# A change to a kernel

A Trainium2 kernel in raw Bass. Each change is traced through the code before it is run; then its result is given, and at the end why.

## The inputs

The reference program's inputs, by name, type and shape:

~~~text
x: float32 [64, 128, 128]
ctx_1024: float32 [64, 77, 128]
L0_attn_w_in: float32 [128, 128]
L0_attn_b_in: float32 [128]
L0_attn_conv_w: float32 [128, 128, 3]
L0_attn_conv_b: float32 [128]
L0_attn_A_log: float32 [128, 16]
L0_attn_D: float32 [128]
L0_attn_w_B: float32 [16, 128]
L0_attn_b_B: float32 [16]
L0_attn_w_C: float32 [16, 128]
L0_attn_b_C: float32 [16]
L0_attn_w_d1: float32 [8, 128]
L0_attn_b_d1: float32 [8]
L0_attn_w_d2: float32 [128, 8]
L0_attn_b_d2: float32 [128]
L0_attn_w_out: float32 [128, 128]
L0_attn_b_out: float32 [128]
L0_xattn_Wq: float32 [1024, 128]
L0_xattn_bq: float32 [1024]
L0_xattn_Wkv: float32 [2048, 128]
L0_xattn_bkv: float32 [2048]
L0_xattn_Wo: float32 [128, 1024]
L0_xattn_bo: float32 [128]
L0_ffn_w1: float32 [128, 512]
L0_ffn_b1: float32 [512]
L0_ffn_w2: float32 [512, 128]
L0_ffn_b2: float32 [128]
L1_attn_g1: float32 [128]
L1_attn_Wq: float32 [1024, 128]
L1_attn_Wkv: float32 [128, 128]
L1_attn_Wout: float32 [128, 1024]
L1_attn_g2: float32 [128]
L1_xattn_Wq: float32 [128, 128]
L1_xattn_bq: float32 [128]
L1_xattn_Wk: float32 [128, 128]
L1_xattn_bk: float32 [128]
L1_xattn_Wv: float32 [128, 128]
L1_xattn_bv: float32 [128]
L1_ffn_w1_w: float32 [512, 128]
L1_ffn_w1_s: float32 [512]
L1_ffn_w2_w: float32 [512, 128]
L1_ffn_w2_s: float32 [512]
L1_ffn_h1_w: float32 [512, 512]
L1_ffn_h1_s: float32 [512]
L1_ffn_h2_w: float32 [512, 512]
L1_ffn_h2_s: float32 [512]
L1_ffn_w3_w: float32 [128, 512]
L1_ffn_w3_s: float32 [128]
~~~

## The kernel

This version passes the check below. Parts that the changes do not touch are left out, as marked.

~~~python
from contextlib import ExitStack
import numpy as np
import concourse.bass as bass
from concourse import mybir
F32 = mybir.dt.float32
BF16 = mybir.dt.bfloat16
I32 = mybir.dt.int32
ALU = mybir.AluOpType
ACT = mybir.ActivationFunctionType
AX = mybir.AxisListType.X
BATCH, SEQ, C, CTX = 64, 128, 128, 77
TOK, CTOK = BATCH * SEQ, BATCH * CTX
# ... lines 13 to 17 left out
FC = FF // 128
class Track:
    def __init__(self, nc, ctx, name, steps):
        self.sem = ctx.enter_context(nc.semaphore(name))
        self.steps = steps.split()
        self.turn = 0
    def step(self, name):
        assert self.steps[self.turn] == name, (self.steps[self.turn], name)
        self.turn = (self.turn + 1) % len(self.steps)
        return self.sem, 1
    def at(self, name, r):
        return self.sem, len(self.steps) * r + self.steps.index(name) + 1
def begun(r):
    return not isinstance(r, int) or r >= 0
def at_columns(eng, first, n):
    return bass.ds(first if isinstance(first, int) else eng.snap(first), n)
def wait_all(eng, *marks):
    marks = [(sem, v if isinstance(v, int) else eng.snap(v)) for sem, v in marks]
    for sem, v in marks:
        eng.wait_ge(sem, v)
# ... lines 38 to 47 left out
def ssm_phase(nc, S, W):
    NB = 4
    G = BATCH // NB
    N = NB * SEQ
# ... lines 52 to 55 left out
    with ExitStack() as ctx:
        def sb(name, shape, dt=F32):
            return ctx.enter_context(nc.sbuf_tensor("a_" + name, shape, dt))
        def ps(name, shape=(128, 512), dt=F32):
            return ctx.enter_context(nc.psum_tensor("a_" + name, list(shape), dt))
        def tr(name, steps):
            return Track(nc, ctx, "a_" + name, steps)
        xf = sb("xf", [128, 2, N])
        xt = sb("xt", [128, 2, N])
        xo = sb("xo", [128, 2, N])
        small = sb("small", [128, 16, NB])
        f1 = sb("f1", [128, N])
        f2 = sb("f2", [128, N])
# ... lines 69 to 71 left out
        conv = sb("conv", [128, N])
# ... lines 73 to 85 left out
        t1 = sb("t1", [128, N])
        t2 = sb("t2", [128, N])
        t3 = sb("t3", [128, N])
        decay = [ps("decay0"), ps("decay1")]
        pc = [ps("pc0"), ps("pc1")]
        py = ps("py")
        pf = ps("pf")
# ... lines 93 to 95 left out
        load_t = ctx.enter_context(nc.semaphore("a_load_t"))
        store = ctx.enter_context(nc.semaphore("a_store"))
        stored_b = ctx.enter_context(nc.semaphore("a_stored_b"))
# ... lines 99 to 105 stand in the diff
        exp_t = tr("exp", "decay")
        pec = tr("pec", "c")
        pey = tr("pey", "y")
# ... lines 109 to 112 left out
        st = tr("st", "sq ln rstd sq2 ln2 rstd2")
        pet = tr("pet", "center var out var2")
        def b4(ap):
            return ap.rearrange("p (b l) -> p b l", b=NB)
        def over(ap):
            return ap.unsqueeze(2).to_broadcast([128, NB, SEQ])
        def unit(g, p, k, lag, main, tail):
            if k >= lag:
                return (g, p, k - lag, SLOTS * g + k - lag) if main else None
            return (g - 1, 1 - p, k - lag + SLOTS, SLOTS * g + k - lag) if tail else None
# ... lines 123 to 127 left out
        with nc.Block() as block:
# ... lines 129 to 162 left out
            def _(pool):
                gp = nc.gpsimd
# ... lines 165 to 187 left out
                def step(g, p, front, main, tail):
                    q = 1 - p
                    for k in range(SLOTS):
                        if main:
                            r = SLOTS * g + k
                            if k == 0:
                                pool.wait_ge(*gf.at("u", g))
                            pool.wait_ge(spread[k % 4], 16 * (4 * g + k // 4 + 1))
                            if begun(r - 4):
                                pool.wait_ge(*vs.at("scan", r - 4))
                            gp.tensor_tensor(bx[:, k % 4, :], bcopy[:, k % 4, :], drive_u[:, p, :],
                                             ALU.mult).then_inc(*bxt.step("bx"))
                        if tail and k == 4:
                            pool.wait_ge(*vt.at("y", g - 1))
                            gp.tensor_tensor(t1[:], t1[:], gate[:, q, :], ALU.mult).then_inc(*gt.step("gated"))
                        lead(front_pool, g, p, k, front)
# ... lines 204 to 207 left out
            def _(pe):
                mm = nc.tensor.matmul
                def sum_y(g, p, k, main, tail):
                    if u := unit(g, p, k, 4, main, tail):
                        gu, _, j, r = u
                        pe.wait_ge(*vs.at("prod", r))
                        if j == 0 and begun(gu - 1):
                            pe.wait_ge(*vt.at("y", gu - 1))
                        mm(py[:], S["ident"][:], prod[:, j % 4, :], start=j == 0, stop=j == SLOTS - 1
                           ).then_inc(*pey.step("y"))
                def step(g, p, front, main, tail):
                    q = 1 - p
                    for k in range(SLOTS):
                        if u := unit(g, p, k, 1, main, tail):
                            gu, pu, j, r = u
                            if j == 0:
                                pe.wait_ge(*gf.at("lo", gu))
                            if begun(r - 2):
                                pe.wait_ge(*vs.at("prod", r - 2))
                            mm(pc[j % 2][:], S["sel"][:, STATES + j, :], bc3[:, pu, :], start=True, stop=True
                               ).then_inc(*pec.step("c"))
                        sum_y(g, p, k, main, tail)
                        if tail:
                            tail_pe(k, g - 1, q)
                        lead(front_pe, g, p, k, front)
                def front_pe(k, g, q):
                    if k == 0:
                        pe.wait_ge(*vf.at("sum", g))
                        if begun(g - 1):
                            pe.wait_ge(*sf.at("relu", g - 1))
# ... lines 238 to 244 stand in the diff
                        pe.wait_ge(*sf.at("rstd", g))
                        mm(pf[:], W["w_in"], f1[:], start=True, stop=True).then_inc(*pef.step("h"))
                    if k == 6:
                        pe.wait_ge(*sf.at("h", g))
                        mm(b4(pf[:]), W["conv"][:, 0, :], hpad[:, :, 0:SEQ], start=True, stop=False)
                    if k == 7:
                        for t in (1, 2):
                            op = mm(b4(pf[:]), W["conv"][:, t, :], hpad[:, :, t:t + SEQ], start=False, stop=t == 2)
                        op.then_inc(*pef.step("conv"))
                    if k == 13:
                        pe.wait_ge(*gf.at("silu", g))
                        pe.wait_ge(*sf.at("e2", g))
                        pe.wait_ge(*sf.at("conv", g))
# ... lines 258 to 260 left out
                        mm(pf[:], S["w_delta"][:], hs[:, q, :], start=True, stop=True).then_inc(*pef.step("z"))
                def tail_pe(k, g, q):
                    if k == 6:
# ... lines 264 to 266 left out
                        mm(pt[:], S["center"][:], t1[:], start=True, stop=True).then_inc(*pet.step("center"))
                    if k == 7:
                        pe.wait_ge(*st.at("sq", g))
                        mm(pv[:], S["mean"][:], t2[:], start=True, stop=True).then_inc(*pet.step("var"))
                    if k == 10:
                        pe.wait_ge(*vt.at("norm", g))
                        pe.wait_ge(load_t, 16 * g + 16)
                        mm(pt[:], S["center2"][:], xt[:, q, :], start=True, stop=False)
                        mm(pt[:], S["cw_out"][:], t1[:], start=False, stop=True).then_inc(*pet.step("out"))
                    if k == 12:
# ... lines 277 to 279 left out
                        mm(pv[:], S["mean"][:], t2[:], start=True, stop=True).then_inc(*pet.step("var2"))
# ... lines 281 to 284 left out
            def _(act):
                A = nc.scalar.activation
                act.wait_ge(*zero.at("hpad", 0))
                nc.scalar.preload_act_table_set("natural_log_exp_and_others")
                def front_act(k, g, q):
                    if k == 1:
# ... lines 291 to 297 stand in the diff
                        act.wait_ge(*sf.at("lnv", g))
                        A(small[:, 3, :], small[:, 2, :], ACT.Exp, scale=-0.5).then_inc(*sf.step("rstd"))
                    if k == 5:
# ... lines 301 to 303 left out
                        for b in range(NB):
                            op = A(h0[:, b, :], b4(pf[:])[:, b, :], ACT.Identity, scale=small[:, 3, b:b + 1],
                                   bias=W["b_in"])
# ... lines 307 to 318 stand in the diff
                    if k == 11:
                        act.wait_ge(*gf.at("cz", g))
                        A(f1[:], zc[:], ACT.Exp, scale=-1.0).then_inc(*sf.step("e1"))
                        act.wait_ge(*sf.at("e1", g))
                        A(f1[:], f1[:], ACT.Ln, bias=1.0).then_inc(*sf.step("ln1"))
                        act.wait_ge(*sf.at("ln1", g))
                        A(f1[:], f1[:], ACT.Exp, scale=-1.0).then_inc(*sf.step("sg1"))
                    if k == 12:
                        act.wait_ge(*vf.at("clip", g))
                        A(sig[:], pf[:], ACT.Exp, scale=-1.0).then_inc(*sf.step("e2"))
                        act.wait_ge(*sf.at("e2", g))
                        A(sig[:], sig[:], ACT.Ln, bias=1.0).then_inc(*sf.step("ln2"))
                        act.wait_ge(*sf.at("ln2", g))
                        A(sig[:], sig[:], ACT.Exp, scale=-1.0).then_inc(*sf.step("sg2"))
                    if k == 13:
# ... lines 334 to 337 left out
                        A(bcf[:], pv[0:96, :], ACT.Identity, bias=W["b_bc"]).then_inc(*sf.step("bc"))
                        if begun(g - 2):
                            act.wait_ge(*pec.at("c", SLOTS * (g - 1) - 1))
                        A(bc3[:, q, :], pv[0:96, :], ACT.Identity, bias=W["b_bc"]).then_inc(*sf.step("hi"))
                    if k == 14:
                        act.wait_ge(*pef.at("z", g))
                        A(f2[:], pf[:], ACT.Abs, bias=S["b_delta"]).then_inc(*sf.step("absz"))
                        act.wait_ge(*sf.at("absz", g))
                        A(f2[:], f2[:], ACT.Exp, scale=-1.0).then_inc(*sf.step("ez"))
# ... lines 347 to 369 left out
                def step(g, p, front, main, tail):
                    for k in range(SLOTS):
# ... lines 372 to 383 left out
                        if main and k == 12:
# ... lines 385 to 387 left out
                            act.dma_start(xt[:, p, :], xin[:, here]).then_inc(load_t, 16)
# ... lines 389 to 400 left out
            def _(dve):
# ... lines 402 to 405 left out
                def front_dve(k, g, q):
                    if k == 0:
                        dve.wait_ge(load, 16 * g + 16)
                        V.tensor_reduce(small[:, 0, :], b4(xf[:, q, :]), AX, ALU.add).then_inc(*vf.step("sum"))
                    if k == 1:
                        dve.wait_ge(*pef.at("mean", g))
                        if begun(g - 1):
# ... lines 413 to 430 stand in the diff
                        dve.wait_ge(*pey.at("y", SLOTS * g + SLOTS - 1))
                        SC(out=t1[:], in0=hs[:, q, :], scalar=W["D"], in1=py[:], op0=ALU.mult, op1=ALU.add
                           ).then_inc(*vt.step("y"))
                    if k == 9:
                        dve.wait_ge(*st.at("rstd", g))
                        V.tensor_tensor(t1[:], pt[:], t3[:], ALU.mult).then_inc(*vt.step("norm"))
                    if k == 15:
# ... lines 438 to 440 left out
                        SC(out=xo[:, q, :], in0=pt[:], scalar=S["c_bout"], in1=t3[:], op0=ALU.add,
                           op1=ALU.mult).then_inc(*vt.step("out"))
                def step(g, p, front, main, tail):
                    for k in range(SLOTS):
                        if tail and k == 4:
                            tail_dve(k, g - 1, 1 - p)
                        if u := unit(g, p, k, 2, main, tail):
                            _, _, j, r = u
                            dve.wait_ge(*exp_t.at("decay", r))
                            dve.wait_ge(*bxt.at("bx", r))
                            V.tensor_tensor_scan(state[:, j % 2, :], decay[j % 2][:], bx[:, j % 4, :],
                                                 0.0, ALU.mult, ALU.add).then_inc(*vs.step("scan"))
                            dve.wait_ge(*vs.at("scan", r))
                            dve.wait_ge(*pec.at("c", r))
                            if begun(r - 4):
                                dve.wait_ge(*pey.at("y", r - 4))
                            V.tensor_tensor(prod[:, j % 4, :], state[:, j % 2, :], pc[j % 2][:], ALU.mult
                                            ).then_inc(*vs.step("prod"))
                        if tail and k != 4:
                            tail_dve(k, g - 1, 1 - p)
                        lead(front_dve, g, p, k, front)
# ... lines 462 to 464 left out
def prepare_phase(nc, S, W):
    with ExitStack() as ctx:
        def ps(name):
            return ctx.enter_context(nc.psum_tensor("p_" + name, [128, 512], F32))
# ... lines 469 to 534 left out
                V.tensor_scalar(cs3[:], S["center"], W["s3"], None, ALU.mult).then_inc(*vmade.step("cs3"))
# ... lines 536 to 567 left out
def cross_phase(nc, S, W):
    NB = 2
    G = BATCH // NB
    N = NB * SEQ
# ... lines 572 to 577 left out
    with ExitStack() as ctx:
        def sb(name, shape, dt=F32):
            return ctx.enter_context(nc.sbuf_tensor("b_" + name, shape, dt))
        def ps(name, width=512):
            return ctx.enter_context(nc.psum_tensor("b_" + name, [128, width], F32))
        def tr(name, steps):
            return Track(nc, ctx, "b_" + name, steps)
        xf = sb("xf", [128, 2, N])
        cf = sb("cf", [128, 2, NC])
        xt = sb("xt", [128, 2, N])
# ... lines 588 to 599 left out
        t1 = sb("t1", [128, N])
        t2 = sb("t2", [128, N])
# ... lines 602 to 605 left out
        py = ps("py")
# ... lines 607 to 610 left out
        load_t = ctx.enter_context(nc.semaphore("b_load_t"))
# ... lines 612 to 622 left out
        vsum = tr("vsum", "sum inv")
# ... lines 624 to 627 left out
        peo = tr("peo", "out var")
        so = tr("so", "sq ln rstd")
        vo = tr("vo", "sum out")
# ... lines 631 to 636 left out
        def unit(g, p, d, lag, main, tail):
            if d >= lag:
                return (g, p, d - lag, SLOTS * g + d - lag) if main else None
            return (g - 1, 1 - p, d - lag + SLOTS, SLOTS * g + d - lag) if tail else None
        with nc.Block() as block:
# ... lines 642 to 672 left out
            def _(pool):
                gp = nc.gpsimd
                gp.memset(ones[:], 1.0).then_inc(*one.step("ones"))
                pool.wait_ge(*one.at("ones", 0))
                def step(g, p, front, main, tail):
                    q = 1 - p
                    for d in range(SLOTS):
                        if u := unit(g, p, d, 0, main, tail):
                            _, _, j, r = u
                            pool.wait_ge(*vsum.at("inv", r))
                            if begun(r - 2):
                                pool.wait_ge(*pet.at("t", r - 2))
                            gp.tensor_tensor(heads(pn[:, j % 2, :]), heads(e[:, j % 2, :]), over(inv[:, j % 2, :], CTX),
                                             ALU.mult).then_inc(*pnt.step("n"))
                        if front and d == 1:
                            pool.wait_ge(load, 16 * g + 32)
                            if begun(g - 1):
                                pool.wait_ge(*pes.at("s", SLOTS * g - 1))
                            gp.tensor_tensor(xs[:, q, :], xf[:, q, :], ones[:], ALU.add).then_inc(*xst.step("x"))
# ... lines 692 to 820 left out
            def _(dve):
                V = nc.vector
                def step(g, p, front, main, tail):
                    q = 1 - p
                    for d in range(SLOTS):
                        if u := unit(g, p, d, 0, main, tail):
# ... lines 827 to 833 left out
                            V.tensor_tensor(e[:, j % 2, :].rearrange("p (i h k) -> p i h k", i=2, k=CTX), banks(pscore[:]),
                                            both.unsqueeze(3).to_broadcast([128, 2, QH, CTX]),
                                            ALU.subtract).then_inc(*vmax.step("sub"))
                        if u := unit(g, p, d, 2, main, tail):
                            gu, pu, j, r = u
                            b, c = j // 2, QH * (j % 2)
                            dve.wait_ge(*pea.at("a", r))
                            V.tensor_tensor(attn[:, pu, c:c + QH, SEQ * b:SEQ * (b + 1)],
                                            pattn[:].rearrange("p (i t) -> p i t", i=QH),
                                            over(W["bv"][:, c:c + QH], SEQ), ALU.add).then_inc(*vatt.step("attn"))
                        if tail and d == 2:
                            dve.wait_ge(*peo.at("out", g - 1))
                            dve.wait_ge(load_t, 16 * g)
                            V.scalar_tensor_tensor(out=t1[:], in0=pout[:, 0:N], scalar=S["c_bo"][:, 0:1], in1=xt[:, q, :],
                                                   op0=ALU.add, op1=ALU.add).then_inc(*vo.step("sum"))
                        if u := unit(g, p, d, 0, main, tail):
                            _, _, j, r = u
                            dve.wait_ge(*expt.at("e", r))
                            V.tensor_reduce(total[:, j % 2, :], heads(e[:, j % 2, :]), AX, ALU.add
                                            ).then_inc(*vsum.step("sum"))
                            dve.wait_ge(*vsum.at("sum", r))
                            V.reciprocal(inv[:, j % 2, :], total[:, j % 2, :]).then_inc(*vsum.step("inv"))
                        if tail and d == 3:
# ... lines 857 to 859 left out
                            V.tensor_tensor(xo[:, q, :], t1[:], t3[:], ALU.mult).then_inc(*vo.step("out"))
                drive(dve, G, step)
def gelu_phase(nc, S, W):
    NB = 4
    G = BATCH // NB
# ... lines 865 to 870 stand in the diff
            return ctx.enter_context(nc.sbuf_tensor("c_" + name, shape, dt))
        def ps(name):
            return ctx.enter_context(nc.psum_tensor("c_" + name, [128, 512], F32))
        def tr(name, steps):
            return Track(nc, ctx, "c_" + name, steps)
        xf = sb("xf", [128, 2, N])
        xt = sb("xt", [128, 2, N])
        xo = sb("xo", [128, 2, N])
        hb = sb("hb", [128, 2, N])
        left = sb("left", [128, 2, N])
        frac = sb("frac", [128, 4, N])
        gl = sb("gl", [128, 4, N])
        ones = sb("ones", [96, N], BF16)
        offset = sb("offset", [128, 1])
# ... lines 885 to 891 stand in the diff
        ph = [ps("ph0"), ps("ph1")]
        po = [ps("po0"), ps("po1")]
        pc = ps("pc")
        pv = ps("pv")
        pg = [ps("pg0"), ps("pg1")]
        load = ctx.enter_context(nc.semaphore("c_load"))
        load_t = ctx.enter_context(nc.semaphore("c_load_t"))
        store = ctx.enter_context(nc.semaphore("c_store"))
        set_up = tr("set_up", "left right offset ones")
# ... lines 901 to 908 stand in the diff
        pe2 = tr("pe2", "o")
        so = tr("so", "sq ln rstd")
        vo = tr("vo", "out")
        vobround = tr("vobround", "o")
        vsum = tr("vsum", "s")
        peo = tr("peo", "center var")
        def unit(g, k, lag, main, tail):
            if k >= lag:
                return (g, k - lag, FC * g + k - lag) if main else None
            return (g - 1, k - lag + FC, FC * g + k - lag) if tail else None
# ... lines 919 to 930 left out
        with nc.Block() as block:
            @block.sync
            def _(sp):
# ... lines 934 to 941 stand in the diff
                        if begun(g - 1):
                            wait_all(sp, peh.at("h", FC * g - 1), (load, 16 * g + 16))
                        else:
                            sp.wait_ge(load, 16 * g + 16)
                        sp.dma_start(xf[:, 1 - p, :], xres[:, ahead]).then_inc(load, 16)
                    if late:
                        done = at_columns(sp, (g - 2) * N, N)
                        sp.wait_ge(*vo.at("out", g - 2))
                        sp.dma_start(xres[:, done], xo[:, p, :]).then_inc(store, 16)
# ... lines 951 to 953 left out
            @block.gpsimd
            def _(pool):
# ... lines 956 to 971 stand in the diff
                                             ).then_inc(*padd.step("y"))
                drive3(pool, step)
            @block.tensor
            def _(pe):
                mm = nc.tensor.matmul
# ... lines 977 to 982 stand in the diff
                                pe.wait_ge(load, 16 * g + 16)
                            if begun(r - 2):
                                pe.wait_ge(*fixed.at("x", r - 2))
# ... lines 986 to 1005 stand in the diff
            def _(act):
                A = nc.scalar.activation
                nc.scalar.preload_act_table_set("gelu_and_others")
# ... lines 1009 to 1020 stand in the diff
                            act.wait_ge(*vfix.at("left", r))
                            if begun(r - 4):
                                act.wait_ge(*padd.at("y", r - 4))
                            A(gl[:, j, :], left[:, j % 2, :], ACT.Gelu, bias=at_left[:]).then_inc(*knots.step("left"))
                            if begun(r - 2):
# ... lines 1026 to 1035 stand in the diff
                            act.wait_ge(*so.at("ln", g - 2))
                            A(t3[:], t3[:], ACT.Exp, scale=-0.5).then_inc(*so.step("rstd"))
                            nc.scalar.preload_act_table_set("gelu_and_others")
                drive3(act, step)
            @block.vector
            def _(dve):
                V = nc.vector
                V.memset(at_left[:], -FINE).then_inc(*set_up.step("left"))
                V.memset(at_right[:], 0.25 - FINE).then_inc(*set_up.step("right"))
                V.memset(offset[:], FINE).then_inc(*set_up.step("offset"))
                V.memset(ones[:], 1.0).then_inc(*set_up.step("ones"))
                def step(g, p, main, tail, late):
# ... lines 1048 to 1088 stand in the diff
    G = BATCH // NB
    N = NB * SEQ
    SLOTS = 8
# ... lines 1092 to 1096 left out
    with ExitStack() as ctx:
        def sb(name, shape, dt=F32):
            return ctx.enter_context(nc.sbuf_tensor("d_" + name, shape, dt))
        def ps(name, width=512):
            return ctx.enter_context(nc.psum_tensor("d_" + name, [128, width], F32))
        def tr(name, steps):
            return Track(nc, ctx, "d_" + name, steps)
        xf = sb("xf", [128, 2, N])
        xt = sb("xt", [128, 2, N])
# ... lines 1106 to 1109 left out
        sq = sb("sq", [128, 2, 2 * N])
# ... lines 1111 to 1120 left out
        t1 = sb("t1", [128, N])
        t2 = sb("t2", [128, N])
# ... lines 1123 to 1130 left out
        load_t = ctx.enter_context(nc.semaphore("d_load_t"))
# ... lines 1132 to 1134 left out
        sf = tr("sf", "sq ln rstd")
        vf = tr("vf", "xn v")
# ... lines 1137 to 1148 left out
        peo = tr("peo", "out0 out1 var center var2")
        so = tr("so", "sq ln rstd sq2 ln2 rstd2")
        vo = tr("vo", "norm sum out")
# ... lines 1152 to 1154 left out
        def piece(table, g, p, k, front, main):
# ... lines 1156 to 1158 left out
            gu, pu = (g + 1, 1 - p) if ahead else (g, p)
# ... lines 1160 to 1168 left out
        with nc.Block() as block:
            @block.sync
            def _(sp):
                def step(g, p, front, main, tail):
                    q = 1 - p
                    if main:
                        here = at_columns(sp, g * N, N)
                        if begun(g - 1):
                            if begun(g - 2):
                                both = [(load_t, 16 * g), vo.at("sum", g - 2)]
                                wait_all(sp, *(both if p == 0 else reversed(both)))
                            else:
                                sp.wait_ge(load_t, 16 * g)
                        sp.dma_start(xt[:, p, :], xres[:, here]).then_inc(load_t, 16)
                    if front and not (isinstance(g, int) and g + 2 >= G):
                        ahead = at_columns(sp, (g + 2) * N, N)
                        if begun(g):
                            wait_all(sp, (load, 16 * g + 32), vf.at("xn", g))
                        else:
                            sp.wait_ge(load, 16)
                        sp.dma_start(xf[:, p, :], xres[:, ahead]).then_inc(load, 16)
                    if tail:
                        back = at_columns(sp, (g - 1) * N, N)
                        sp.wait_ge(*vo.at("out", g - 1))
                        sp.dma_start(xres[:, back], xo[:, q, :]).then_inc(store, 16)
# ... lines 1194 to 1197 left out
            def _(pool):
                gp = nc.gpsimd
# ... lines 1200 to 1206 left out
                def step(g, p, front, main, tail):
                    for j in range(UNITS):
                        if main:
                            r = UNITS * g + j
                            for odd in range(2):
                                pool.wait_ge(*ext.at(f"e{odd}", r))
                                half = pr[:, j % 2, odd, :].rearrange("p (i t) -> p i t", i=QP)
                                gp.tensor_tensor(half, half, keep[:].unsqueeze(1).to_broadcast([128, QP, SEQ]), ALU.mult
                                                 ).then_inc(*gmt.step(f"m{odd}"))
# ... lines 1216 to 1388 left out
            def _(dve):
                V = nc.vector
                SC = V.scalar_tensor_tensor
                def step(g, p, front, main, tail):
                    q = 1 - p
                    for k in range(SLOTS):
                        if u := piece(UNIT, g, p, k, front, main):
                            gu, pu, i, r, bank = u
# ... lines 1397 to 1415 left out
                        if u := piece(LENGTH, g, p, k, front, main):
                            gu, pu, i, r, bank = u
# ... lines 1418 to 1422 left out
                        if u := summed(g, p, k, main, tail):
                            gu, pu, j, r = u
# ... lines 1425 to 1436 left out
                            V.tensor_tensor(t1[:], t1[:], xt[:, q, :], ALU.add).then_inc(*vo.step("sum"))
# ... lines 1438 to 1443 left out
def single_phase(nc, S, W):
    NB = 4
    G = BATCH // NB
    N = NB * SEQ
    NC = NB * CTX
    xres = S["x"]
    with ExitStack() as ctx:
        def sb(name, shape, dt=F32):
            return ctx.enter_context(nc.sbuf_tensor("e_" + name, shape, dt))
        def ps(name):
            return ctx.enter_context(nc.psum_tensor("e_" + name, [128, 512], F32))
        def tr(name, steps):
            return Track(nc, ctx, "e_" + name, steps)
        xf = sb("xf", [128, 2, N])
        cf = sb("cf", [128, 2, NC])
        xt = sb("xt", [128, 2, N])
# ... lines 1460 to 1466 left out
        small = sb("small", [128, 3, NB])
        t1 = sb("t1", [128, N])
        t2 = sb("t2", [128, N])
# ... lines 1470 to 1475 left out
        po = ps("po")
# ... lines 1477 to 1479 left out
        load_t = ctx.enter_context(nc.semaphore("e_load_t"))
        store = ctx.enter_context(nc.semaphore("e_store"))
        pef = tr("pef", "q k v")
        sf = tr("sf", "q k")
        vf = tr("vf", "v")
# ... lines 1485 to 1488 left out
        peo = tr("peo", "out var")
        so = tr("so", "sq ln rstd")
        vo = tr("vo", "sum out")
# ... lines 1492 to 1571 left out
                def step(g, p, front, main, tail):
                    if main:
                        pool.wait_ge(*vm.at("inv", g))
                        if begun(g - 1):
                            pool.wait_ge(*pem.at("t", g - 1))
                        nc.gpsimd.tensor_tensor(heads(pn[:]), heads(e[:]), over(small[:, 2, :]), ALU.mult
                                                ).then_inc(*gm.step("n"))
# ... lines 1579 to 1583 left out
                def step(g, p, front, main, tail):
                    q = 1 - p
                    if tail:
                        act.wait_ge(*vo.at("sum", g - 1))
                        A(t2[:], t1[:], ACT.Square).then_inc(*so.step("sq"))
                    if main:
                        act.wait_ge(*vm.at("sub", g))
                        A(e[:], e[:], ACT.Exp, scale=C ** -0.5).then_inc(*sm.step("e"))
                    if front:
                        act.wait_ge(*pef.at("q", g + 1))
                        A(qt[:, q, :], pq[:], ACT.Identity, bias=W["xbq"]).then_inc(*sf.step("q"))
                        act.wait_ge(*pef.at("k", g + 1))
                        A(kt[:, q, :], pk[:, 0:NC], ACT.Identity, bias=W["xbk"]).then_inc(*sf.step("k"))
                    if tail:
                        act.wait_ge(*peo.at("var", g - 1))
                        A(t3[:], pv[:], ACT.Ln, bias=S["eps"]).then_inc(*so.step("ln"))
                        act.wait_ge(*so.at("ln", g - 1))
                        A(t3[:], t3[:], ACT.Exp, scale=-0.5).then_inc(*so.step("rstd"))
                    if main:
                        act.wait_ge(*pem.at("t", g))
                        A(pt_sb[:, p, :], ptr[0:CTX, :], ACT.Copy).then_inc(*sm.step("p"))
# ... lines 1605 to 1624 left out
                        V.tensor_tensor(heads(e[:]), scores, over(small[:, 0, :]), ALU.subtract).then_inc(*vm.step("sub"))
                        dve.wait_ge(*sm.at("e", g))
                        V.tensor_reduce(small[:, 1, :], heads(e[:]), AX, ALU.add).then_inc(*vm.step("sum"))
# ... lines 1628 to 1638 left out
def ffn_phase(nc, S, W):
    NB = 4
    G = BATCH // NB
    N = NB * SEQ
    SLOTS = 2 * FC
    xres = S["x"]
    with ExitStack() as ctx:
        def sb(name, shape, dt=F32):
            return ctx.enter_context(nc.sbuf_tensor("f_" + name, shape, dt))
        def ps(name):
            return ctx.enter_context(nc.psum_tensor("f_" + name, [128, 512], F32))
        def tr(name, steps):
            return Track(nc, ctx, "f_" + name, steps)
        xf = sb("xf", [128, 2, N])
        xt = sb("xt", [128, 2, N])
# ... lines 1654 to 1656 left out
        hb = sb("hb", [128, FC, N])
        hc = sb("hc", [128, FC, N])
        t1 = sb("t1", [128, N])
        t2 = sb("t2", [128, N])
# ... lines 1661 to 1663 left out
        po = ps("po")
# ... lines 1665 to 1668 left out
        load_t = ctx.enter_context(nc.semaphore("f_load_t"))
        store = ctx.enter_context(nc.semaphore("f_store"))
        pef = tr("pef", "ab")
        sf = tr("sf", "tanh")
        vf = tr("vf", "half prod")
        pem = tr("pem", "h")
        sm = tr("sm", "gelu")
        peo = tr("peo", "out var")
        so = tr("so", "sq ln rstd")
        vo = tr("vo", "sum out")
# ... lines 1679 to 1797 left out
                            V.tensor_tensor(t1[:], po[:], xt[:, q, :], ALU.add).then_inc(*vo.step("sum"))
# ... lines 1799 to 1805 left out
def setup_phase(nc, S, A, L):
    with ExitStack() as ctx:
# ... lines 1808 to 1813 left out
        po = ctx.enter_context(nc.psum_tensor("s_po", [128, 512], F32))
# ... lines 1815 to 1818 left out
        W = S["W"]
# ... lines 1820 to 1835 left out
                nc.tensor.matmul(po[:, 0:128], wo[:], S["center"][:], start=True, stop=True)
                nc.tensor.matmul(po[:, 128:129], S["center"][:], W["b_out"], start=True, stop=True
                                 ).then_inc(*made.step("p"))
# ... lines 1839 to 1869 left out
    at, out = 0, {}
# ... lines 1871 to 1877 left out
        def sb(name, shape, dt=F32):
            return ctx.enter_context(nc.sbuf_tensor(name, shape, dt))
        S, W = {}, {}
# ... lines 1881 to 1920 left out
def kernel(**inputs):
# ... lines 1922 to 1925 left out
    I = {k: _np.asarray(v) for k, v in inputs.items()}
# ... lines 1927 to 1941 left out
    wb = dict(wq=chunks(I["L0_xattn_Wq"]), bq=col(I["L0_xattn_bq"], PAIRS),
# ... lines 1943 to 1950 left out
              f1=I["L1_ffn_w1_w"].T, f2=I["L1_ffn_w2_w"].T, s1=col(I["L1_ffn_w1_s"], FC), s2=col(I["L1_ffn_w2_s"], FC),
# ... lines 1952 to 1956 left out
    center = one - f(1 / 128)
    consts = dict(ident=one, mean=_np.full((128, 128), 1 / 128, f), mean_all=_np.full((128, 128), 1 / 16384, f),
                  center=center, center2=2 * center, pair=_np.kron(_np.eye(2, dtype=f), _np.ones((64, 64), f)),
# ... lines 1960 to 1965 left out
    given, A = {}, {}
# ... lines 1967 to 1969 left out
        A[name] = nc.dram_tensor("in_" + name, a.shape, _mybir.dt.from_np(a.dtype), kind="ExternalInput").ap()
# ... lines 1971 to 1974 left out
~~~

## The check

Each version is built for the chip and then run in the instruction-level simulator with its race detector on. The run must end, and the outputs must be finite and agree with the reference within bounds. A version can fail by a data race, a semaphore race, a deadlock, NaN or inf, wrong values, a read of memory that it has not written, or a refusal by the build. The simulator fills memory that was never written with NaN and refuses most reads of bytes that still belong to an earlier tile.

## Change 1, to the kernel above

~~~diff
--- before.py
+++ after.py
@@ -99,7 +99,7 @@
         spread = [ctx.enter_context(nc.semaphore(f"a_spread{i}")) for i in range(4)]
         zero = tr("zero", "hpad")
         dzero = tr("dzero", "decay0 decay1")
-        vf = tr("vf", "sum sub ssum csum csub cssum clip")
+        vf = tr("vf", "sum sub csub clip")
         sf = tr("sf", "sq lnv rstd h conv csq clnv crstd e1 ln1 sg1 e2 ln2 sg2 bc hi absz ez lz relu mid")
         pef = tr("pef", "mean var h conv bc z")
         gf = tr("gf", "cz silu gate r1 lo delta u")
@@ -238,7 +238,7 @@
                         mm(pf[:, 0:NB], S["mean_all"][:], small[:, 0, :], start=True, stop=True
                            ).then_inc(*pef.step("mean"))
                     if k == 3:
-                        pe.wait_ge(*vf.at("ssum", g))
+                        pe.wait_ge(*sf.at("sq", g))
                         mm(pf[:, 0:NB], S["mean_all"][:], small[:, 1, :], start=True, stop=True
                            ).then_inc(*pef.step("var"))
                     if k == 5:
@@ -291,7 +291,9 @@
                         act.wait_ge(*vf.at("sub", g))
                         if begun(g - 1):
                             act.wait_ge(*gf.at("delta", g - 1))
-                        A(f2[:], f1[:], ACT.Square).then_inc(*sf.step("sq"))
+                        for b in range(NB):
+                            op = A(b4(f2[:])[:, b, :], b4(f1[:])[:, b, :], ACT.Square, accum_out=small[:, 1, b:b + 1])
+                        op.then_inc(*sf.step("sq"))
                     if k == 3:
                         act.wait_ge(*pef.at("var", g))
                         A(small[:, 2, :], pf[:, 0:NB], ACT.Ln, bias=S["eps"]).then_inc(*sf.step("lnv"))
@@ -307,12 +309,17 @@
                         op.then_inc(*sf.step("h"))
                     if k == 7:
                         act.wait_ge(*pef.at("conv", g))
-                        A(conv[:], pf[:], ACT.Identity, bias=W["conv_b"]).then_inc(*sf.step("conv"))
+                        for b in range(NB):
+                            op = A(b4(conv[:])[:, b, :], b4(pf[:])[:, b, :], ACT.Identity, bias=W["conv_b"],
+                                   accum_out=small[:, 4, b:b + 1])
+                        op.then_inc(*sf.step("conv"))
                     if k == 9:
                         act.wait_ge(*vf.at("csub", g))
-                        A(f2[:], f1[:], ACT.Square).then_inc(*sf.step("csq"))
+                        for b in range(NB):
+                            op = A(b4(f2[:])[:, b, :], b4(f1[:])[:, b, :], ACT.Square, accum_out=small[:, 5, b:b + 1])
+                        op.then_inc(*sf.step("csq"))
                     if k == 10:
-                        act.wait_ge(*vf.at("cssum", g))
+                        act.wait_ge(*sf.at("csq", g))
                         A(small[:, 6, :], small[:, 5, :], ACT.Ln, scale=1.0 / SEQ, bias=S["eps"]).then_inc(*sf.step("clnv"))
                         act.wait_ge(*sf.at("clnv", g))
                         A(small[:, 7, :], small[:, 6, :], ACT.Exp, scale=-0.5).then_inc(*sf.step("crstd"))
@@ -413,18 +420,11 @@
                             dve.wait_ge(*gf.at("silu", g - 1))
                         V.tensor_tensor(b4(f1[:]), b4(xf[:, q, :]), over(pf[:, 0:NB]), ALU.subtract
                                         ).then_inc(*vf.step("sub"))
-                    if k == 2:
-                        dve.wait_ge(*sf.at("sq", g))
-                        V.tensor_reduce(small[:, 1, :], b4(f2[:]), AX, ALU.add).then_inc(*vf.step("ssum"))
                     if k == 9:
                         dve.wait_ge(*sf.at("conv", g))
-                        V.tensor_reduce(small[:, 4, :], b4(conv[:]), AX, ALU.add).then_inc(*vf.step("csum"))
-                        dve.wait_ge(*vf.at("csum", g))
                         SC(out=b4(f1[:]), in0=over(small[:, 4, :]), scalar=-1.0 / SEQ, in1=b4(conv[:]),
                            op0=ALU.mult, op1=ALU.add).then_inc(*vf.step("csub"))
                     if k == 10:
-                        dve.wait_ge(*sf.at("csq", g))
-                        V.tensor_reduce(small[:, 5, :], b4(f2[:]), AX, ALU.add).then_inc(*vf.step("cssum"))
                         V.tensor_scalar(b4(pf[:]), h0, -40.0, None, ALU.max).then_inc(*vf.step("clip"))
                 def tail_dve(k, g, q):
                     if k == 4:
@@ -865,6 +865,8 @@
     N = NB * SEQ
     FINE = 1.5 * 2 ** 23 / 256
     KNOTS = 64
+    QUARTERS = 1.5 * 2 ** 23 / 64
+    QUARTERS_BITS = 0x48400000
     xres = S["x"]
     with ExitStack() as ctx:
         def sb(name, shape, dt=F32):
@@ -885,7 +887,6 @@
         y = sb("y", [128, 2, N])
         at_left = sb("at_left", [128, 1])
         at_right = sb("at_right", [128, 1])
-        ob = sb("ob", [128, N])
         t1 = sb("t1", [128, N])
         t2 = sb("t2", [128, N])
         t3 = sb("t3", [128, N])
@@ -901,8 +902,7 @@
         peh = tr("peh", "h")
         knots = tr("knots", "left right")
         fixed = tr("fixed", "x")
-        vfix = tr("vfix", "left")
-        pfrac = tr("pfrac", "f")
+        vfix = tr("vfix", "left f")
         vslope = tr("vslope", "d t")
         padd = tr("padd", "y")
         vround = tr("vround", "y")
@@ -934,8 +934,10 @@
                 def step(g, p, main, tail, late):
                     if tail:
                         back = at_columns(sp, (g - 1) * N, N)
-                        if begun(g - 2):
-                            sp.wait_ge(*vsum.at("s", g - 2))
+                        if begun(g - 3):
+                            wait_all(sp, vsum.at("s", g - 3), (load_t, 16 * (g - 1)))
+                        elif begun(g - 2):
+                            sp.wait_ge(load_t, 16 * (g - 1))
                         sp.dma_start(xt[:, 1 - p, :], xres[:, back]).then_inc(load_t, 16)
                     if main and not (isinstance(g, int) and g + 1 >= G):
                         ahead = at_columns(sp, (g + 1) * N, N)
@@ -956,16 +958,11 @@
                 gp = nc.gpsimd
                 def step(g, p, main, tail, late):
                     for k in range(FC):
-                        if u := unit(g, k, 1, main, tail):
-                            _, j, r = u
-                            pool.wait_ge(*vfix.at("left", r))
-                            if begun(r - 4):
-                                pool.wait_ge(*padd.at("y", r - 4))
-                            gp.tensor_tensor(frac[:, j, :], hb[:, j % 2, :], left[:, j % 2, :], ALU.subtract
-                                             ).then_inc(*pfrac.step("f"))
-                        if u := unit(g, k, 2, main, tail):
+                        if u := unit(g, k, 3, main, tail):
                             _, j, r = u
                             pool.wait_ge(*vslope.at("t", r))
+                            if begun(r - 1):
+                                pool.wait_ge(*vround.at("y", r - 1))
                             if begun(r - 2):
                                 pool.wait_ge(*pe2.at("o", r - 2))
                             gp.tensor_tensor(y[:, j % 2, :], frac[:, j, :], gl[:, j, :], ALU.add
@@ -977,6 +974,11 @@
                 pe.wait_ge(*set_up.at("ones", 0))
                 def step(g, p, main, tail, late):
                     for k in range(FC):
+                        if late and k == 1:
+                            pe.wait_ge(*vsum.at("s", g - 2))
+                            if begun(g - 3):
+                                pe.wait_ge(*vo.at("out", g - 3))
+                            mm(pc[:], S["center"], t1[:], start=True, stop=True).then_inc(*peo.step("center"))
                         if u := unit(g, k, 0, main, tail):
                             _, j, r = u
                             if j == 0:
@@ -986,20 +988,15 @@
                             mm(ph[j % 2][:], W["w1"][:, 128 * j:128 * (j + 1)], xf[:, p, :], start=True, stop=False)
                             mm(ph[j % 2][:], S["b1"][:, 128 * j:128 * (j + 1)], ones[:], start=False, stop=True
                                ).then_inc(*peh.step("h"))
-                        if late and k == 0:
-                            pe.wait_ge(*vsum.at("s", g - 2))
-                            pe.wait_ge(vo.sem, g - 2) if begun(g - 3) else None
-                            mm(pc[:], S["center"], t1[:], start=True, stop=True).then_inc(*peo.step("center"))
                         if late and k == 1:
                             pe.wait_ge(*so.at("sq", g - 2))
                             mm(pv[:], S["mean"], t2[:], start=True, stop=True).then_inc(*peo.step("var"))
-                        if u := unit(g, k, 3, main, tail):
+                        if u := unit(g, k, 4, main, tail):
                             gu, j, r = u
-                            pu = p if k >= 3 else 1 - p
                             pe.wait_ge(*vround.at("y", r))
                             if j == 0 and begun(gu - 2):
-                                pe.wait_ge(*vobround.at("o", gu - 2))
-                            mm(po[pu][:], W["w2"][:, 128 * j:128 * (j + 1)], y[:, j % 2, :], start=j == 0,
+                                pe.wait_ge(*vsum.at("s", gu - 2))
+                            mm(po[1 - p][:], W["w2"][:, 128 * j:128 * (j + 1)], y[:, j % 2, :], start=j == 0,
                                stop=j == FC - 1).then_inc(*pe2.step("o"))
                 drive3(pe, step)
             @block.scalar
@@ -1009,12 +1006,14 @@
                 act.wait_ge(*set_up.at("offset", 0))
                 def step(g, p, main, tail, late):
                     for k in range(FC):
+                        if late and k == 1:
+                            act.wait_ge(*peo.at("center", g - 2))
+                            A(t2[:], pc[:], ACT.Square).then_inc(*so.step("sq"))
                         if u := unit(g, k, 0, main, tail):
                             _, j, r = u
                             act.wait_ge(*peh.at("h", r))
                             if begun(r - 2):
-                                act.wait_ge(*pfrac.at("f", r - 2))
-                                act.wait_ge(*vfix.at("left", r - 2))
+                                act.wait_ge(*vfix.at("f", r - 2))
                             A(hb[:, j % 2, :], ph[j % 2][:], ACT.Identity, bias=offset[:]).then_inc(*fixed.step("x"))
                         if u := unit(g, k, 1, main, tail):
                             _, j, r = u
@@ -1026,10 +1025,7 @@
                                 act.wait_ge(*vslope.at("t", r - 2))
                             A(pg[j % 2][:], left[:, j % 2, :], ACT.Gelu, bias=at_right[:]
                               ).then_inc(*knots.step("right"))
-                        if late and k == 0:
-                            act.wait_ge(*peo.at("center", g - 2))
-                            A(t2[:], pc[:], ACT.Square).then_inc(*so.step("sq"))
-                        if late and k == 2:
+                        if late and k == 1:
                             nc.scalar.preload_act_table_set("natural_log_exp_and_others")
                             act.wait_ge(*peo.at("var", g - 2))
                             A(t3[:], pv[:], ACT.Ln, bias=S["eps"]).then_inc(*so.step("ln"))
@@ -1048,41 +1044,45 @@
                     for k in range(FC):
                         if u := unit(g, k, 3, main, tail):
                             _, j, r = u
-                            dve.wait_ge(*padd.at("y", r))
-                            V.tensor_scalar(y[:, j % 2, :], y[:, j % 2, :], FINE, FINE, ALU.add, ALU.subtract
-                                            ).then_inc(*vround.step("y"))
-                        if u := unit(g, k, 2, main, tail):
-                            _, j, r = u
                             dve.wait_ge(*knots.at("right", r))
                             V.tensor_tensor(pg[j % 2][:], pg[j % 2][:], gl[:, j, :], ALU.subtract
                                             ).then_inc(*vslope.step("d"))
-                            dve.wait_ge(*pfrac.at("f", r))
+                            dve.wait_ge(*vfix.at("f", r))
                             dve.wait_ge(*vslope.at("d", r))
-                            V.scalar_tensor_tensor(out=frac[:, j, :], in0=frac[:, j, :], scalar=4.0,
-                                                   in1=pg[j % 2][:], op0=ALU.mult, op1=ALU.mult
+                            V.scalar_tensor_tensor(out=frac[:, j, :], in0=frac[:, j, :], scalar=QUARTERS,
+                                                   in1=pg[j % 2][:], op0=ALU.subtract, op1=ALU.mult
                                                    ).then_inc(*vslope.step("t"))
-                        if u := unit(g, k, 0, main, tail):
+                        if late and k == 0:
+                            dve.wait_ge(*pe2.at("o", FC * (g - 1) - 1))
+                            V.tensor_scalar(po[p][:], po[p][:], W["b2"], FINE, ALU.add, ALU.add
+                                            ).then_inc(*vobround.step("o"))
+                            dve.wait_ge(*vobround.at("o", g - 2))
+                            dve.wait_ge(load_t, 16 * (g - 1))
+                            if begun(g - 3):
+                                dve.wait_ge(*peo.at("center", g - 3))
+                            V.scalar_tensor_tensor(out=t1[:], in0=po[p][:], scalar=FINE, in1=xt[:, p, :],
+                                                   op0=ALU.subtract, op1=ALU.add).then_inc(*vsum.step("s"))
+                        if u := unit(g, k, 1, main, tail):
                             _, j, r = u
                             dve.wait_ge(*fixed.at("x", r))
                             if begun(r - 2):
                                 dve.wait_ge(*knots.at("right", r - 2))
                             V.tensor_scalar(left[:, j % 2, :].bitcast(I32), hb[:, j % 2, :].bitcast(I32), -KNOTS, None,
                                             ALU.bitwise_and).then_inc(*vfix.step("left"))
+                            if begun(r - 4):
+                                dve.wait_ge(*padd.at("y", r - 4))
+                            V.tensor_scalar(frac[:, j, :].bitcast(I32), hb[:, j % 2, :].bitcast(I32), KNOTS - 1,
+                                            QUARTERS_BITS, ALU.bitwise_and, ALU.bitwise_or).then_inc(*vfix.step("f"))
+                        if u := unit(g, k, 4, main, tail):
+                            _, j, r = u
+                            dve.wait_ge(*padd.at("y", r))
+                            V.tensor_scalar(y[:, j % 2, :], y[:, j % 2, :], FINE, FINE, ALU.add, ALU.subtract
+                                            ).then_inc(*vround.step("y"))
                         if late and k == 3:
                             dve.wait_ge(*so.at("rstd", g - 2))
                             if begun(g - 3):
                                 dve.wait_ge(store, 16 * (g - 2))
                             V.tensor_tensor(xo[:, p, :], pc[:], t3[:], ALU.mult).then_inc(*vo.step("out"))
-                        if tail and k == 3:
-                            dve.wait_ge(*pe2.at("o", FC * g - 1))
-                            V.tensor_scalar(ob[:], po[1 - p][:], W["b2"], FINE, ALU.add, ALU.add
-                                            ).then_inc(*vobround.step("o"))
-                            dve.wait_ge(*vobround.at("o", g - 1))
-                            dve.wait_ge(load_t, 16 * g)
-                            if begun(g - 2):
-                                dve.wait_ge(*peo.at("center", g - 2))
-                            V.scalar_tensor_tensor(out=t1[:], in0=ob[:], scalar=FINE, in1=xt[:, 1 - p, :],
-                                                   op0=ALU.subtract, op1=ALU.add).then_inc(*vsum.step("s"))
                 drive3(dve, step)
 def causal_phase(nc, S, W):
     NB = 2
~~~

### Trace

1. The diff, in order.
   - ssm: `vf` shrinks to four steps, `sum sub csub clip`.
   - PE at k 3 waits on `sf` `sq` instead of `ssum`.
   - ACT `sq`, `conv` and `csq` become four per-batch activations with `accum_out` into `small[:, 1]`, `small[:, 4]` and `small[:, 5]`. ACT `clnv` waits on `csq`.
   - DVE loses three reduces and their waits.
   - gelu: constants `QUARTERS` and `QUARTERS_BITS` arrive and `ob` goes. `vfix` becomes `left f` and `pfrac` goes.
   - The `xt` load has new waits. Pool keeps only the add, at lag 3. PE moves center to k 1 and w2 to lag 4 into `po[1 - p]`. ACT moves Square and Ln to k 1. DVE is reordered and rounds in place in `po`.

2. ssm counts. The printed DVE order is sum (k 0), sub (k 1), csub (k 9), clip (k 10), which is the new `vf` string. For g=0 the values are 1, 2, 3, 4, and for g=5 they are 21 to 24. Printed users name only these four. Lines left out could name another step, but nothing printed shows it.

3. Is the statistic complete when PE reads it? `op.then_inc(*sf.step("sq"))` sits on the b=3 activation. The Trainium skill's PSUM page states that ScalarE's queue is strict FIFO, so b=0..2 are ahead of it. `small[:, 1, b:b + 1]` is [128,1] fp32, and the four columns are all written before `sq` fires. The ScalarE page lists an accumulator output, and the tables page says that it adds along the free dim. The skill does not spell out the builder's reset between instructions; each instruction names its own output column, the ordinary use of `accum_out`.

4. Overwrites of those columns.
   - Column 1 was read by PE `var` of g-1, and ACT waited on `pef.at("var", g-1)` before `lnv` in the previous front.
   - Column 4 was read by DVE csub of g-1, on which ACT waited before `csq`.
   - Column 5 was read by ACT's own `clnv`, on which it waited.
   None of the three columns is left open.

5. Waits that vanished with the reduces. PE's `var` overwrites `pf[:, 0:NB]`, which DVE sub reads. The `sq` ops follow `act.wait_ge(*vf.at("sub", g))`, so `sq` implies sub. DVE csub overwrites `f1`, read by Square and the h matmul; `sf.at("conv", g)` follows `sq`, and conv follows h through `hpad` and `pef`. DVE clip writes `pf` without the `csq` wait. Its last reader there is the ACT conv group, on whose last op DVE waited at k 9, and PE's z waits on `e2`. Does `f2` suffer? Its squares now have no reader. Absz comes after the `csq` wait, and the `delta` wait before Square stays.

6. Values in ssm. The conv sum is taken after the bias, as the reduce of `conv` was. `clnv` still divides by SEQ and `mean_all` is unchanged, so only summation order shifts.

7. gelu bit arithmetic. FINE is 49152 with a spacing of 1/256, so the low six bits of `hb` count 256ths inside a quarter. `QUARTERS_BITS` 0x48400000 has exponent 144, which is 2^17 times 1.5 = 196608, equal to `QUARTERS` = 12582912/64. Its spacing is 1/64. Low bits 37 give 196608 + 37/64, and the subtraction gives 37/64 exactly, the old 4 × 37/256. The DVE operands page says bitwise ops pass raw bits, with immediates as raw patterns. Both immediates also fit an int32. Everything is int32 in SBUF, so the operands are legal.

8. `vfix` values: left of r is 2r+1 and f is 2r+2. The two follow each other on one FIFO engine, so increments stay ordered. ACT overwrites `hb` after `f` of r-2, hence after both readers. `left` waits on `knots.right` of r-2. `frac` waits on `padd` of r-4, its last reader, and `vslope` `t` waits on `f`.

9. Slot-by-slot cycle test, writing s = 4g + k. DVE runs slope s-3, left and f s-1, round s-4. ACT runs fixed s and knots s-1. Pool runs add s-3. PE runs h s and w2 s-4. Slope s-3 needs knots from ACT slot s-2. Left s-1 needs fixed from ACT slot s-1. Knots s-1 need left s-1 and `t` s-3, both in DVE slot s. Pool s-3 needs `t` (DVE slot s), round s-4 (DVE slot s) and `pe2` s-5 (PE slot s-1). Round s-4 needs `padd` s-4 from Pool slot s-1. For s=20, Pool adds 17 after round 16, which needs only add 16. No edge points forward. For the first trips, r=0 to 3 skip the unborn waits.

10. The late chain at step g. DVE k 0 waits for `pe2` unit 4(g-1)-1, issued by PE in step g-1 at k 3. PE center at k 1 precedes its h, and ACT Square precedes fixed at k 1. PE var follows h, and Ln comes last in ACT k 1. Center therefore needs only DVE slot 0, var needs Square, and out comes in DVE k 3. At g=G+1 the unit calls give None once both flags are false, and DVE waits for unit 4G-1, the last.

11. `po` banks. Group g-1 goes to `po[1 - p]`, while DVE works on group g-2 in `po[p]`: the other bank. Reuse waits on `vsum` of gu-2, which follows the in-place rounding. Those in-place writes are fp32, legal in PSUM, and the sum has one PSUM input. `pc` waits on `vo` of g-3, which equals the old literal g-2. `t1` waits on center g-3. `t2` is safe because ACT earlier awaited var of g-3, and `t3` follows that `vo` wait.

12. `load_t`: could two loads share the count? Step g loads group g-1 as load number g, after `16 * (g - 1)` has arrived. DVE in step g waits on that same value for group g-2, so it is unambiguous. `xt[1 - p]` held group g-3, released by `vsum` of g-3. At g=1 there are no waits, and at g=2 only 16.

13. Pool and PE on `y`: the add waits on `pe2` r-2, round on `padd` r, w2 on round r. `ob` has no remaining printed use, so space falls.

14. The riskiest new access is the in-place `po[p]` rounding beside PE's accumulation, closed by `pe2.at("o", FC * (g - 1) - 1)` and `vsum.at("s", gu - 2)`. The remaining doubt is accumulator handling and the omitted lines. No printed fault stands, so a pass is expected.

Verdict before the run: it passes the check (chance of passing: 83 in 100).

### Result

The version passed the check. It also gave the right result on a Trainium2 chip.

## Why change 1 passed

A near version failed with a semaphore race:

~~~text
SemaphoreRace: DVE (I-7512) waits for semaphore $155 c_load_t >= 16, which can be met by SP (I-6429) (incremented it to 16) and also by SP (I-6433) (incremented it to 32): on hardware the wait may pass after either.
~~~

From that version to this one:

~~~diff
--- before.py
+++ after.py
@@ -936,5 +936,7 @@
                         back = at_columns(sp, (g - 1) * N, N)
                         if begun(g - 3):
-                            sp.wait_ge(*vsum.at("s", g - 3))
+                            wait_all(sp, vsum.at("s", g - 3), (load_t, 16 * (g - 1)))
+                        elif begun(g - 2):
+                            sp.wait_ge(load_t, 16 * (g - 1))
                         sp.dma_start(xt[:, 1 - p, :], xres[:, back]).then_inc(load_t, 16)
                     if main and not (isinstance(g, int) and g + 1 >= G):
~~~

The near version broke at the gelu `xt` loads, which all share `load_t`. SP's step g issues load number g for group g-1. DVE's `late` block in step g waits `dve.wait_ge(load_t, 16 * (g - 1))`, one load behind.

The old kernel held load g behind `vsum.at("s", g - 2)`. That sum came after DVE's wait for 16·(g-1), so load g-1 had landed first.

The change lags the sum by one step, so SP now waits on `vsum.at("s", g - 3)`. That frees the `xt` slot but implies only 16·(g-2). The near version stopped there. At g=2 it had no wait at all, so loads 1 and 2 could be in flight together, and DVE's wait for 16 could be met by either. The message says this: `c_load_t >= 16`, met by SP I-6429 (to 16) and SP I-6433 (to 32).

The differing lines add `(load_t, 16 * (g - 1))` for later steps and `elif begun(g - 2): sp.wait_ge(load_t, 16 * (g - 1))`, which is 16 at g=2. At g=1 no earlier load on `load_t` is in flight.

The deciding rule is in the message and on the Trainium skill's DMA page: two DMAs in flight must not share one semaphore while a wait that counts only the earlier one is still open, because early engine completions of the later one can fill the count.

The trace in hindsight. Step 12 decided it: load g is issued "after `16 * (g - 1)` has arrived", with "At g=1 there are no waits, and at g=2 only 16". The near version lacks exactly those waits. Step 14 named the `po[p]` rounding as riskiest; the near run shows that the load count was a fragile place.

Step 10 overstates: "Center therefore needs only DVE slot 0". PE also waits on `vo.at("out", g - 3)`, from DVE's k 3 one step earlier; step 11 has that wait, and nothing closes into a cycle.

Step 2 rested partly on left-out lines for `vf` users, and step 3 left the builder's accumulator reset open. The pass and the chip run settle both for this kernel.

To carry over. When a consumer of DMA loads that share one semaphore is moved later, check whether the issuer's buffer-release wait still implies that the previous load has landed, at the first trips as well as in the steady loop.
